# A change to a kernel

A Trainium2 kernel in Tile for eight cores. Each change is traced through the code before it is run; then its result is given, and at the end why.

## The inputs

From the reference program:

~~~python
kernel_name = 'mk_vit_tower_postln_d1_tok_img1024_r4_1adfb1'
~~~

The reference program's inputs, by name, type and shape, before any split over the cores:

~~~text
x: bfloat16 [64, 3, 96, 96]
L0_tok_ln1_g: bfloat16 [768]
L0_tok_ln1_b: bfloat16 [768]
L0_tok_W_proj: bfloat16 [768, 256]
L0_tok_b_proj: bfloat16 [256]
L0_tok_ln2_g: bfloat16 [256]
L0_tok_ln2_b: bfloat16 [256]
L0_tok_cls_token: bfloat16 [1, 1, 256]
L0_tok_pos_emb: bfloat16 [1, 37, 256]
L0_attn_Wq: bfloat16 [256, 256]
L0_attn_bq: bfloat16 [256]
L0_attn_Wk: bfloat16 [256, 256]
L0_attn_bk: bfloat16 [256]
L0_attn_Wv: bfloat16 [256, 256]
L0_attn_bv: bfloat16 [256]
L0_attn_Wo: bfloat16 [256, 256]
L0_attn_bo: bfloat16 [256]
L0_ffn_W_qkv: bfloat16 [256, 768]
L0_ffn_b_qkv: bfloat16 [768]
L0_ffn_W_gate: bfloat16 [256, 8]
L0_ffn_b_gate: bfloat16 [8]
L0_ffn_W_experts: bfloat16 [8, 256, 256]
L0_ffn_b_experts: bfloat16 [8, 256]
~~~

## The kernel

This version passes the check below.

~~~python
import numpy as np
import ml_dtypes
import concourse.bass as bass
import concourse.tile as tile
from concourse import mybir
BF = mybir.dt.bfloat16
F32 = mybir.dt.float32
ALU = mybir.AluOpType
ACT = mybir.ActivationFunctionType
AX = mybir.AxisListType
NWARM = 6
LAG = 5.0
def input_shard_spec():
    return {"x": (("core_a", "core_b", "hbm"), None, None, None)}
def _consts():
    c = np.zeros((128, 128 + 5 * 74), np.float32)
    c[:, :128] = np.eye(128)
    for u, base in enumerate((0, 64)):
        for j in range(37):
            c[base + j, 128 + (2 * u) * 74 + j] = 1.0
            c[base + j, 128 + (2 * u + 1) * 74 + 37 + j] = 1.0
    for j in range(74):
        c[j % 37, 128 + 4 * 74 + j] = 1.0
        c[37 + (j % 37 == 0), 128 + 4 * 74 + j] = 1.0
    return c.astype(ml_dtypes.bfloat16)
def kernel(tc, ins, outs):
    nc = tc.nc
    out = outs[0]
    V, S, P, T, Y = nc.vector, nc.scalar, nc.gpsimd, nc.tensor, nc.sync
    cst_d = nc.inline_tensor(_consts(), "cst_tab")
    from contextlib import ExitStack
    es = ExitStack()
    with es:
        W = es.enter_context(tc.sbuf_pool(name="wts", bufs=1))
        wk = es.enter_context(tc.sbuf_pool(name="work", bufs=2))
        ps = es.enter_context(tc.psum_pool(name="ps", bufs=4))
        def bank(q):
            return ps.tile([128, 512], F32, name=f"ps{q}", tag=f"ps{q}", bufs=4 - q)
        X3 = W.tile([72, 2, 1536], BF, name="X3")
        Wr = W.tile([128, 2, 3, 256], BF, name="Wr")
        g1 = W.tile([128, 6], BF, name="g1")
        b1 = W.tile([128, 6], BF, name="b1")
        cst = W.tile([128, 128 + 370], BF, name="cst")
        x = ins["x"]
        ones = W.tile([128, 128], BF, name="ones")
        V.memset(ones[:], 1.0)
        warm = W.tile([128, 512], BF, name="warm")
        V.memset(warm[:], 0.0)
        wb = bank(1)
        for _ in range(NWARM):
            T.matmul(wb[:], ones[:], warm[:], start=True, stop=True)
        GB = W.tile([128, 6, 96], BF, name="GB")
        V.memset(GB[:], 0.0)
        xv = x[:, :, :, :].rearrange("(q b) c (h ph) w -> q (b c h) (ph w)", q=2, ph=16)
        Y.dma_start(out=X3[:, 0, :], in_=xv[0])
        S.dma_start(out=cst[:], in_=cst_d[:, :])
        S.dma_start(out=Wr[:].rearrange("p f c e -> p f (c e)"),
                    in_=ins["L0_tok_W_proj"][:, :].rearrange("(f p c) e -> p f (c e)", f=2, c=3))
        S.preload_act_table_set("natural_log_exp_and_others")
        Y.dma_start(out=g1[:].rearrange("p (f c) -> p f c", f=2),
                    in_=ins["L0_tok_ln1_g"][:].rearrange("(f p c) -> p f c", f=2, c=3), allow_slow_non_contiguous=True)
        Y.dma_start(out=X3[:, 1, :], in_=xv[1])
        Y.dma_start(out=b1[:].rearrange("p (f c) -> p f c", f=2),
                    in_=ins["L0_tok_ln1_b"][:].rearrange("(f p c) -> p f c", f=2, c=3), allow_slow_non_contiguous=True)
        ident = cst[:, 0:128]
        sel = [cst[:, 128 + 74 * i:128 + 74 * (i + 1)] for i in range(4)]
        araw = []
        for n in ("Wq", "Wk", "Wv", "Wo"):
            t = W.tile([128, 2, 256], BF, name="raw" + n)
            Y.dma_start(out=t[:], in_=ins["L0_attn_" + n][:, :].rearrange("(o p) i -> p o i", p=128))
            araw.append(t)
        ROWS = W.tile([128, 4, 256], BF, name="ROWS")
        V.memset(ROWS[:], 0.0)
        bprow, bqrow, bq2row, borow = [ROWS[:, i, :] for i in range(4)]
        bgrow = W.tile([128, 8], BF, name="bgrow")
        V.memset(bgrow[:], 0.0)
        BE = W.tile([128, 256], BF, name="BE")
        V.memset(BE[:], 0.0)
        GPr = W.tile([39, 512], BF, name="GPr")
        V.memset(GPr[:], 0.0)
        P.dma_start(out=bprow[0:1], in_=ins["L0_tok_b_proj"][:].unsqueeze(0))
        P.dma_start(out=GPr[37:38, 0:256], in_=ins["L0_tok_ln2_g"][:].unsqueeze(0))
        P.dma_start(out=GPr[0:37, 256:512], in_=ins["L0_tok_pos_emb"][0])
        P.dma_start(out=GPr[37:38, 256:512], in_=ins["L0_tok_ln2_b"][:].unsqueeze(0))
        P.dma_start(out=GPr[38:39, 256:512], in_=ins["L0_tok_cls_token"][0])
        Y.dma_start(out=bqrow[0:1], in_=ins["L0_attn_bq"][:].unsqueeze(0))
        Y.dma_start(out=borow[0:1], in_=ins["L0_attn_bo"][:].unsqueeze(0))
        bvc = W.tile([128, 2], BF, name="bvc")
        Y.dma_start(out=bvc[:], in_=ins["L0_attn_bv"][:].rearrange("(o p) -> p o", p=128), allow_slow_non_contiguous=True)
        Wf = W.tile([128, 2, 768], BF, name="Wf")
        Y.dma_start(out=Wf[:], in_=ins["L0_ffn_W_qkv"][:, :].rearrange("(o p) i -> p o i", p=128))
        Y.dma_start(out=bq2row[0:1], in_=ins["L0_ffn_b_qkv"][0:256].unsqueeze(0))
        Wg = W.tile([128, 2, 8], BF, name="Wg")
        Y.dma_start(out=Wg[:], in_=ins["L0_ffn_W_gate"][:, :].rearrange("(o p) i -> p o i", p=128), allow_slow_non_contiguous=True)
        Y.dma_start(out=bgrow[0:1], in_=ins["L0_ffn_b_gate"][:].unsqueeze(0))
        Y.dma_start(out=BE[0:8, :], in_=ins["L0_ffn_b_experts"][:, :])
        Y.dma_start(out=BE[8:9, :], in_=ins["L0_ffn_b_qkv"][512:768].unsqueeze(0))
        We = W.tile([128, 8, 2, 256], BF, name="We")
        for e in range(0, 8, 2):
            Y.dma_start(out=We[:, e:e + 2].rearrange("p e o f -> p (e o) f"),
                        in_=ins["L0_ffn_W_experts"][e:e + 2].rearrange("e (o p) f -> p (e o) f", p=128))
        XT = [W.tile([128, 6, 2, 74], BF, name=f"XT{q}") for q in range(2)]
        for q in range(2):
            V.memset(XT[q][:, :, :, 0:74:37], 0.0)
        eps5 = W.tile([128, 1], F32, name="eps5")
        V.memset(eps5[:], 1e-5)
        R = W.tile([96, 4, 74], BF, name="R")
        P.memset(R[64:96], 1.0)
        e32 = W.tile([96, 96], BF, name="e32")
        P.memset(e32[:], 0.0)
        P.memset(e32[0:1, 32:33], 1.0)
        e32c = W.tile([96, 1], BF, name="e32c")
        P.memset(e32c[:], 0.0)
        P.memset(e32c[32:33, :], 1.0)
        g1f = W.tile([128, 6], F32, name="g1f")
        WqM = W.tile([128, 2, 4, 128], BF, name="WqM")
        P.memset(WqM[:], 0.0)
        def mask_cols(dst, par):
            return dst.rearrange("p (f two) (g r) -> p f two g r", two=2, r=32)[:, :, par, :, par * 16:par * 16 + 16]
        def head_cols(src, par):
            return src.rearrange("p (f g r) -> p f g r", f=2, r=32)[:, :, :, par * 16:par * 16 + 16]
        Wr6 = Wr[:].rearrange("p f c e -> p (f c) e")
        vps, epsvs = [None, None], [None, None]
        Wp = W.tile([128, 6, 256], BF, name="Wp")
        CB = W.tile([96, 256], BF, name="CB")
        Xw = [W.tile([72, 6, 256], BF, name=f"Xw{q}") for q in range(2)]
        SQ = [W.tile([128, 6, 148], BF, name=f"sq{q}") for q in range(2)]
        XF = [t[:].rearrange("p j u t -> p j (u t)") for t in XT]
        def x_windows(q):
            V.tensor_copy(Xw[q][:].rearrange("p w (a r) -> p w a r", a=16), X3[:, q, :].rearrange("p (a w r) -> p w a r", a=16, w=6))
        def x_transpose(q):
            tiles = []
            for f in range(2):
                t = bank(q)
                tb = t[:, 0:216].bitcast(BF)
                for w in range(6):
                    T.transpose(tb[:, w * 72:(w + 1) * 72], Xw[q][:, w, f * 128:(f + 1) * 128], ident[0:72, 0:72])
                tiles.append(tb)
            return tiles
        def x_evac(q, tiles):
            for f in range(2):
                src_ = tiles[f].rearrange("p (w b c h) -> p c b h w", w=6, b=4, c=3)
                dst_ = XT[q][:, 3 * f:3 * f + 3].rearrange("p c u (b t) -> p c (u b) t", b=2)[:, :, :, 1:37].rearrange("p c b (h w) -> p c b h w", w=6)
                (V.tensor_copy, S.copy)[f](dst_, src_)
            xa, sa = XF[q], SQ[q]
            V.tensor_tensor(sa[:, 0:3], xa[:, 0:3], xa[:, 0:3], op=ALU.mult)
            S.square(sa[:, 3:6], xa[:, 3:6])
        def x_sums(q):
            sp = bank(q)
            for k in range(2):
                for j in range(6):
                    T.matmul(sp[0:64, k * 148:(k + 1) * 148], ones[:, 0:64], (XF[q], SQ[q])[k][:, j, :],
                             start=(j == 0), stop=(j == 5))
            return sp
        def x_stats(q, sp):
            Rq = R[:, 2 * q:2 * q + 2, :].rearrange("p a b -> p (a b)")
            m2 = wk.tile([64, 148], F32, name="m2")
            S.activation(m2[:], sp[0:64, 0:148], ACT.Square, scale=1.0 / 768)
            V.tensor_scalar(Rq[0:32], sp[0:32, 0:148], 1.0 / 768, None, op0=ALU.mult)
            var = wk.tile([64, 148], F32, name="var")
            V.scalar_tensor_tensor(var[:], sp[0:64, 148:296], 1.0 / 768, m2[:], op0=ALU.mult, op1=ALU.subtract)
            lnv = wk.tile([64, 148], F32, name="lnv")
            S.activation(lnv[32:64], var[32:64], ACT.Ln, bias=eps5[32:64])
            S.activation(Rq[32:64], lnv[32:64], ACT.Exp, scale=0.5)
        def x_proj(q):
            vps[q] = vp = bank(q)
            for pr in range(2):
                for j in range(6):
                    T.matmul(vp[0:74, pr * 256:(pr + 1) * 256], XT[q][:, j, pr, :], Wp[:, j, :], start=(j == 0 and pr == 0), stop=False)
        def x_bias(q):
            vp = vps[q]
            for pr in range(2):
                T.matmul(vp[0:74, pr * 256:(pr + 1) * 256], R[:, 2 * q + pr, :], CB[:], start=False, stop=(pr == 1))
            stp = bank(q)
            for u in range(2):
                T.matmul(stp[0:74, u:u + 1], R[:, 2 * q + u, :], e32c[:], start=True, stop=True)
            epsv = wk.tile([74, 2], F32, name="epsv")
            S.activation(epsv[:], stp[0:74, 0:2], ACT.Square, scale=float(np.sqrt(1e-5)))
            epsvs[q] = epsv
        WkT = W.tile([128, 2, 256], BF, name="WkT")
        WvT = W.tile([128, 2, 256], BF, name="WvT")
        WoT = W.tile([128, 2, 256], BF, name="WoT")
        GP = W.tile([74, 512], BF, name="GP")
        G2, PB = GP[:, 0:256], GP[:, 256:512]
        boB = W.tile([74, 256], BF, name="boB")
        bvb = W.tile([128, 2, 74], BF, name="bvb")
        P.tensor_copy(bvb[:], bvc[:].unsqueeze(2).broadcast_to([128, 2, 74]))
        BQ = []
        for li, src in enumerate((bqrow, bq2row)):
            t = W.tile([128, 4, 128], BF, name=f"BQ{li}")
            P.memset(t[:], 0.0)
            for par in range(2):
                P.tensor_copy(mask_cols(t[:], par), head_cols(src, par))
            BQ.append(t)
        Wq2M = W.tile([128, 2, 4, 128], BF, name="Wq2M")
        P.memset(Wq2M[:], 0.0)
        for it in range(2):
            for par in range(2):
                P.tensor_copy(mask_cols(Wq2M[:, it], par), head_cols(Wf[:, it, 0:256], par))
        ones2 = W.tile([128, 148], BF, name="ones2")
        P.memset(ones2[:], 1.0)
        def prep_w(wi, q):
            pt = bank(q)
            ptb = pt[:, 0:256].bitcast(BF).rearrange("p (i o) -> p i o", i=2)
            for it in range(2):
                for o in range(2):
                    T.transpose(ptb[:, it, o * 128:(o + 1) * 128], araw[wi][:, o, it * 128:(it + 1) * 128], ident)
            if wi == 0:
                for it in range(2):
                    for par in range(2):
                        S.copy(mask_cols(WqM[:, it], par), head_cols(ptb[:, it], par))
            else:
                S.copy([None, WkT, WvT, WoT][wi][:], ptb)
        def prep_gp(q):
            gp = bank(q)
            T.matmul(gp[0:74, :], cst[0:39, 424:498], GPr[:], start=True, stop=True)
            S.copy(GP[:], gp[0:74, :])
        def prep_bo(q):
            pb = bank(q)
            for it in range(2):
                T.matmul(pb[0:74, 0:256], bvb[:, it, :], WoT[:, it, :], start=(it == 0), stop=False)
            T.matmul(pb[0:74, 0:256], ones[:, 0:74], borow[:], start=False, stop=True)
            S.copy(boB[:], pb[0:74, 0:256])
        ET = mybir.EngineType
        class LN:
            def __init__(self, dst, src, eps):
                self.dst, self.src, self.eps = dst, src, eps
            def stats(self):
                st = wk.tile([74, 2, 6], F32, name="st", bufs=4)
                self.mv = wk.tile([74, 2, 2], F32, name="mv", bufs=4)
                for u in range(2):
                    V.bn_stats(st[:, u], self.src[:, u])
                for u in range(2):
                    V.bn_aggr(self.mv[:, u], st[:, u])
            def rstd(self):
                mv = self.mv
                l = wk.tile([74, 2], F32, name="l", bufs=4)
                self.rs = rs = wk.tile([74, 2], F32, name="rs", bufs=4)
                if self.eps is None:
                    S.activation(l[:], mv[:, :, 1], ACT.Ln, bias=eps5[0:74])
                else:
                    V.tensor_tensor(l[:], mv[:, :, 1], self.eps, op=ALU.add)
                    S.activation(l[:], l[:], ACT.Ln)
                S.activation(rs[:], l[:], ACT.Exp, scale=-0.5)
            def apply(self):
                rs, mv = self.rs, self.mv
                nm = wk.tile([74, 1], F32, name="nmr", bufs=4)
                V.scalar_tensor_tensor(nm[:], mv[:, 1, 0:1], -1.0, rs[:, 1:2], op0=ALU.mult, op1=ALU.mult)
                V.tensor_scalar(self.dst[:, 0], self.src[:, 0], mv[:, 0, 0:1], rs[:, 0:1], op0=ALU.subtract, op1=ALU.mult)
                S.activation(self.dst[:, 1], self.src[:, 1], ACT.Identity, scale=rs[:, 1:2], bias=nm[:])
        def transpose_to(dst, src, q):
            t = bank(q)
            tb = t[:, 0:148].bitcast(BF).rearrange("p (u f q) -> p u f q", u=2, f=2)
            for u in range(2):
                for ft in range(2):
                    T.transpose(tb[:, u, ft, :], src[:, u, ft * 128:(ft + 1) * 128], ident[0:74, 0:74])
            S.copy(dst, tb)
        def pairs(t):
            return t[0:74].rearrange("p (u e) -> p u e", u=2)
        h_tm = W.tile([74, 4, 256], BF, name="h_tm")
        hres = W.tile([74, 4, 256], BF, name="hres")
        hT = W.tile([128, 4, 2, 74], BF, name="hT")
        h2 = W.tile([74, 4, 256], BF, name="h2")
        h2T = W.tile([128, 4, 2, 74], BF, name="h2T")
        fin = [W.tile([74, 512 + 8 * q], BF, name=f"fin{q}") for q in range(2)]
        P.memset(fin[1][:, 512:520], 0.0)
        RZ = [W.tile([128, 2, 2, 16], F32, name=f"RZ{q}") for q in range(2)]
        PAD = 32
        class Attn:
            def __init__(self, li, xT, wq, wk_, wv, bq):
                self.li, self.xT, self.wq, self.wk, self.wv, self.bq = li, xT, wq, wk_, wv, bq
                self.V = W.tile([128, 4, 16, 17], BF, name=f"V{li}")
                P.memset(self.V[:, :, :, 16:17], 1.0)
                self.Pt = []
                for q in range(2):
                    t = W.tile([128, 1184 + PAD], BF, name=f"Pt{li}{q}")
                    P.memset(t[:, 1184:], 1.0)
                    self.Pt.append(t)
                self.QK = [W.tile([128, 6, 2, 74], BF, name=f"QK{li}{q}") for q in range(2)]
                self.A = [[W.tile([128, 256], BF, name=f"A{li}{q}{a}") for a in range(2)] for q in range(2)]
                self.sb, self.bk = [None, None], [None, None]
            def qk(self, q, half):
                xq = self.xT[:, 2 * q:2 * q + 2]
                t = bank(q)
                for k in range(3):
                    o_ = t[:, k * 148:(k + 1) * 148].rearrange("p (u c) -> p u c", u=2)
                    s = 2 * half + k
                    if k < 2:
                        T.matmul(t[:, k * 148:(k + 1) * 148], self.bq[:, s, :], ones2[:], start=True, stop=False)
                    for it in range(2):
                        w_ = self.wq[:, it, s, :] if k < 2 else self.wk[:, it, half * 128:(half + 1) * 128]
                        T.matmul(o_, w_, xq[:, :, it, :], start=(it == 0 and k == 2), stop=(it == 1))
                (S.copy, V.tensor_copy)[half](self.QK[q][:, 3 * half:3 * half + 3].rearrange("p s u c -> p (s u c)"), t[:, 0:444])
            def v(self, q):
                xq = self.xT[:, 2 * q:2 * q + 2]
                t = bank(q)
                for u in range(2):
                    for it in range(2):
                        T.matmul(t[0:64, u * 256:(u + 1) * 256], xq[:, u, it, 0:64], self.wv[:, it, :], start=(it == 0), stop=(it == 1))
                    for it in range(2):
                        T.matmul(t[64:101, u * 256:(u + 1) * 256], xq[:, u, it, 37:74], self.wv[:, it, :], start=(it == 0), stop=(it == 1))
                S.copy(self.V[0:101, 2 * q:2 * q + 2, :, 0:16], t[0:101].rearrange("p (u h d) -> p u h d", u=2, h=16))
            def scores(self, q, ft, D=None):
                if ft == 0:
                    self.sb[q] = [bank(q) for _ in range(4)]
                sb, QK, last = self.sb[q], self.QK[q], D is None
                for i_ in (range(3), range(3, 4)):
                    for u, i in [(u, i) for u in range(2) for i in i_]:
                        r = slice(32 * i, 32 * i + 32)
                        c = slice((u * 2 + ft) * 74, (u * 2 + ft) * 74 + 74)
                        T.matmul(sb[i][0:64, c], QK[r, 3 * ft + 2, u, 0:64],
                                 QK[r, 3 * ft:3 * ft + 2, u, 0:37], start=True, stop=last, tile_position=(32 * i, 0))
                        if not last:
                            T.matmul(sb[i][0:64, c], ones[0:37, 0:64], D[i][0:37, c], start=False, stop=True, tile_position=(0, 0))
                        T.matmul(sb[i][64:101, c], QK[r, 3 * ft + 2, u, 37:74],
                                 QK[r, 3 * ft:3 * ft + 2, u, 37:74], start=True, stop=last, tile_position=(32 * i, 64))
                        if not last:
                            T.matmul(sb[i][64:101, c], ones[64:101, 0:37], D[i][64:101, c], start=False, stop=True, tile_position=(64, 64))
            def exps(self, q):
                for i in range(4):
                    S.activation(self.Pt[q][0:101, i * 296:(i + 1) * 296], self.sb[q][i][0:101, 0:296], ACT.Exp, scale=0.25)
            def row_max(self, q):
                QK, D = self.QK[q], []
                idq = wk.tile([128, 37], BF, name="idq", bufs=1)
                V.tensor_tensor(idq[:], ident[:, 0:37], ident[:, 64:101], op=ALU.add)
                for i in range(4):
                    r = slice(32 * i, 32 * i + 32)
                    t = bank(q)
                    for g in range(8):
                        u, ft, par = g // 4, (g // 2) % 2, g % 2
                        T.matmul(t[0:64, g * 37:(g + 1) * 37], QK[r, 3 * ft + par, u, 0:64],
                                 QK[r, 3 * ft + 2, u, 0:37], start=True, stop=True, tile_position=(32 * i, 0))
                        T.matmul(t[64:101, g * 37:(g + 1) * 37], QK[r, 3 * ft + par, u, 37:74],
                                 QK[r, 3 * ft + 2, u, 37:74], start=True, stop=True, tile_position=(32 * i, 64))
                    mx = wk.tile([128, 8], F32, name="mx")
                    V.tensor_reduce(mx[0:101], t[0:101, 0:296].rearrange("p (g k) -> p g k", g=8), axis=AX.X, op=ALU.max)
                    V.tensor_scalar(mx[0:101], mx[0:101], -1.0, None, op0=ALU.mult)
                    d = wk.tile([128, 296], BF, name=f"D{i}", bufs=1)
                    V.tensor_tensor(d[0:101].rearrange("p (g k) -> p g k", g=8), mx[0:101].unsqueeze(2).broadcast_to([101, 8, 37]),
                                    idq[0:101].unsqueeze(1).broadcast_to([101, 8, 37]), op=ALU.mult)
                    D.append(d)
                return D
            def pv(self, q):
                Pt = self.Pt[q]
                bk = self.bk[q] = [bank(q), bank(q)]
                for i in range(4):
                    for ft in range(2):
                        for par in range(2):
                            h = 8 * ft + 2 * i + par
                            for ab in range(2):
                                for u in range(2):
                                    kb, M = 64 * ab, (64, 37)[u]
                                    off = i * 296 + (u * 2 + ft) * 74 + par * 37
                                    T.matmul(bk[ab][64 * u:64 * u + M, h * 17:h * 17 + 17], Pt[kb:kb + 37, off:off + M],
                                             self.V[kb:kb + 37, 2 * q + u, h, :], start=True, stop=True, tile_position=(kb, 64 * u))
            def norm(self, q):
                for ab in range(2):
                    ov = self.bk[q][ab][:, 0:272].rearrange("p (h d) -> p h d", h=16)
                    rz = RZ[q][0:101, self.li, ab]
                    V.reciprocal(rz, ov[0:101, :, 16])
                    V.tensor_tensor(self.A[q][ab][0:101, :].rearrange("p (h d) -> p h d", h=16), ov[0:101, :, 0:16],
                                    rz.unsqueeze(2).broadcast_to([101, 16, 16]), op=ALU.mult)
        at1 = Attn(0, hT, WqM, WkT, WvT, BQ[0])
        at2 = Attn(1, h2T, Wq2M, Wf[:, :, 256:512], Wf[:, :, 512:768], BQ[1])
        Cs = [W.tile([74, 2, 128], BF, name=f"C{q}") for q in range(2)]
        for q in range(2):
            P.memset(Cs[q][:], 0.0)
            P.memset(Cs[q][:, :, 8:9], 1.0)
        class Stream:
            def __init__(self, q):
                self.q = q
                self.sl = slice(2 * q, 2 * q + 2)
                self.aT = W.tile([128, 2, 2, 74], BF, name=f"aT{q}")
                self.zn = W.tile([74, 2, 256], BF, name=f"zn{q}")
                self.xs = W.tile([128, 2, 8, 2, 74], BF, name=f"xs{q}")
                self.Cb = W.tile([128, 2, 9, 74], BF, name=f"Cb{q}")
            def e_stats(self):
                self.ln = LN(self.zn[:], pairs(vps[self.q]), epsvs[self.q][:])
                self.ln.stats()
            def ln_rstd(self):
                self.ln.rstd()
            def ln_apply(self):
                self.ln.apply()
            def e_h(self):
                zn, hq = self.zn, h_tm[:, self.sl, :]
                V.tensor_tensor(zn[:], zn[:], G2.unsqueeze(1).broadcast_to([74, 2, 256]), op=ALU.mult)
                V.tensor_tensor(hq, zn[:], PB.unsqueeze(1).broadcast_to([74, 2, 256]), op=ALU.add)
            def e_res(self):
                hq = h_tm[:, self.sl, :]
                P.tensor_tensor(hres[:, self.sl, :], hq, boB[:].unsqueeze(1).broadcast_to([74, 2, 256]), op=ALU.add)
            def e_T(self):
                transpose_to(hT[:, self.sl], h_tm[:, self.sl, :], self.q)
            def sel_T(self):
                q, A = self.q, at1.A[self.q]
                t = bank(q)
                tv = t[:, 0:296].rearrange("p (u f q) -> p u f q", u=2, f=2)
                for u in range(2):
                    for ft in range(2):
                        for ab in range(2):
                            T.matmul(tv[:, u, ft, :], A[ab][0:101, ft * 128:(ft + 1) * 128], sel[2 * u + ab][0:101], start=(ab == 0), stop=(ab == 1))
                S.copy(self.aT[:], tv)
            def res(self):
                self.r_ = bank(self.q)
                for u in range(2):
                    T.matmul(pairs(self.r_)[:, u], ident[0:74, 0:74], hres[:, 2 * self.q + u, :], start=(u == 0), stop=False)
            def wo(self):
                for u in range(2):
                    for it in range(2):
                        T.matmul(pairs(self.r_)[:, u], self.aT[:, u, it, :], WoT[:, it, :], start=False, stop=(u + it == 2))
                self.ln = LN(h2[:, self.sl, :], pairs(self.r_), None)
            def ln_stats(self):
                self.ln.stats()
            def h2_T(self):
                transpose_to(h2T[:, self.sl], h2[:, self.sl, :], self.q)
            def g_logits(self):
                q = self.q
                lg = bank(q)
                self.lv = lg[0:74, 0:16].rearrange("p (u e) -> p u e", u=2)
                for u in range(2):
                    for it in range(2):
                        T.matmul(self.lv[:, u], h2T[:, 2 * q + u, it, :], Wg[:, it, :], start=(it == 0), stop=False)
                    T.matmul(self.lv[:, u], ones[:, 0:74], bgrow[:], start=False, stop=True)
            def g_soft(self):
                lv = self.lv
                m8 = wk.tile([74, 2, 8], F32, name="m8")
                nm = wk.tile([74, 2], F32, name="nm")
                ex = wk.tile([74, 2, 8], F32, name="ex")
                sm = wk.tile([74, 2], F32, name="sm")
                em = wk.tile([74, 2, 8], F32, name="em")
                for u in range(2):
                    V.max(m8[:, u], lv[:, u])
                V.tensor_scalar(nm[:], m8[:, :, 0], -1.0, None, op0=ALU.mult)
                for u in range(2):
                    S.activation(ex[:, u], lv[:, u], ACT.Exp, bias=nm[:, u:u + 1], accum_out=sm[:, u:u + 1])
                self.m8, self.ex, self.sm, self.em = m8, ex, sm, em
            def g_comb(self):
                lv, m8, ex, sm, em = self.lv, self.m8, self.ex, self.sm, self.em
                V.reciprocal(sm[:], sm[:])
                for u in range(2):
                    V.scalar_tensor_tensor(em[:, u], lv[:, u], m8[:, u, 1:2], ex[:, u], op0=ALU.is_ge, op1=ALU.mult)
                for u in range(2):
                    V.tensor_scalar(Cs[self.q][:, u, 0:8], em[:, u], sm[:, u:u + 1], None, op0=ALU.mult)
            def g_bcast(self, u):
                C = Cs[self.q]
                cbp = [bank(self.q), bank(self.q)]
                for e in range(9):
                    w_ = C[:, u, e:e + 1].broadcast_to([74, 128]) if e < 8 else C[:, u]
                    T.matmul(cbp[e // 5][:, (e % 5) * 74:(e % 5 + 1) * 74], w_, ident[0:74, 0:74], start=True, stop=True)
                S.copy(self.Cb[:, u, 0:5], cbp[0][:, 0:370].rearrange("p (e c) -> p e c", e=5))
                S.copy(self.Cb[:, u, 5:9], cbp[1][:, 0:296].rearrange("p (e c) -> p e c", e=4))
            def g_xs(self, u):
                V.tensor_tensor(self.xs[:, u], self.Cb[:, u, 0:8].unsqueeze(2).broadcast_to([128, 8, 2, 74]),
                                h2T[:, 2 * self.q + u].unsqueeze(1).broadcast_to([128, 8, 2, 74]), op=ALU.mult)
            def check(self):
                q = self.q
                rz = RZ[q][0:101].rearrange("p l a h -> p (l a h)")
                big = wk.tile([128, 64], F32, name="big")
                bad = wk.tile([128, 64], BF, name="bad")
                P.tensor_scalar(big[0:101], rz, 1e-30, 1e30, op0=ALU.is_lt, op1=ALU.mult)
                P.tensor_tensor(bad[0:101], big[0:101], rz, op=ALU.add)
                t = bank(q)
                T.matmul(t[0:74, 0:64], ones[0:101, 0:74], bad[0:101], start=True, stop=True)
                m = wk.tile([74, 8], F32, name="m")
                V.max(m[:], t[0:74, 0:64])
                V.tensor_scalar(fin[1][:, 512 + q:513 + q], m[:, 0:1], 1e20, None, op0=ALU.is_ge)
            def again(self):
                self.safe(at1)
                self.res()
                self.sel_T()
                self.wo()
                self.ln_stats()
                self.ln_rstd()
                self.ln_apply()
                self.h2_T()
                self.safe(at2)
                self.g_logits()
                self.g_soft()
                self.g_comb()
                for u in range(2):
                    self.g_bcast(u)
                    self.g_xs(u)
                self.moe(0)
                self.moe(1)
                self.o_T()
                self.ln_stats()
                self.ln_rstd()
                self.ln_apply()
            def safe(self, a):
                q = self.q
                a.qk(q, 0)
                a.v(q)
                a.qk(q, 1)
                D = a.row_max(q)
                a.scores(q, 0, D)
                a.scores(q, 1, D)
                a.exps(q)
                a.pv(q)
                a.norm(q)
            def moe(self, ft):
                q = self.q
                if ft == 0:
                    self.xo = wk.tile([128, 2, 2, 74], BF, name="xo")
                fs = slice(ft * 128, (ft + 1) * 128)
                fm = bank(q)
                T.matmul(fm[:, 0:148], BE[:, fs], self.Cb[:, :, 8, :], start=True, stop=False)
                for e in range(8):
                    for it in range(2):
                        T.matmul(fm[:, 0:148], We[:, e, it, fs], self.xs[:, :, e, it, :], start=False, stop=False)
                for u in range(2):
                    for ab in range(2):
                        T.matmul(fm[:, u * 74:(u + 1) * 74], at2.A[q][ab][0:101, fs], sel[2 * u + ab][0:101], start=False, stop=(u + ab == 2))
                V.tensor_tensor(self.xo[:, :, ft, :], fm[:, 0:148].rearrange("p (u t) -> p u t", u=2), h2T[:, self.sl, ft, :], op=ALU.add)
            def o_T(self):
                r_ = bank(self.q)
                rb = r_[0:74, 0:256].bitcast(BF).rearrange("p (u e) -> p u e", u=2)
                for u in range(2):
                    for ft in range(2):
                        T.transpose(rb[:, u, ft * 128:(ft + 1) * 128], self.xo[:, u, ft, :], ident)
                self.ln = LN(fin[self.q][:, 0:512].rearrange("p (u e) -> p u e", u=2), rb, None)
        every = [W.tile([74, 8, 512 + 8 * q], BF, name=f"every{q}") for q in range(2)]
        ov = out[:, :, :].rearrange("(r a two) t e -> a (two t) r e", r=8, two=2)
        def gather(q):
            with tc.collective(replica_groups=[list(range(8))], shared_outs=[every[q][:]], sems=1) as cc:
                (recv,) = cc.sems
                inc = cc.remote_dma_broadcast_einops(every[q][:], fin[q][:], remote_sem=recv, repeat="R p f -> S p R f")
                cc.wait_inc(recv, inc, acquire=[every[q][:]])
            for u in range(2):
                (Y, (Y, S)[q])[u].dma_start(out=ov[2 * q + u], in_=every[q][:, :, u * 256:(u + 1) * 256])
        st = [Stream(q) for q in range(2)]
        def steps(q, t):
            s = st[q]
            L = []
            def add(dt, fn, *a):
                L.append((t + dt, q, fn, a))
            add(0.0, s.e_stats)
            add(1.0, s.ln_rstd)
            add(1.7, s.ln_apply)
            add(2.4, s.e_h)
            add(3.2, s.e_T)
            for a, b in ((at1, 4.1), (at2, 14.4)):
                add(b, a.qk, q, 0)
                add(b + 0.6, a.v, q)
                add(b + 1.1, a.qk, q, 1)
                add(b + 1.5, a.scores, q, 0)
                add(b + 1.9, a.scores, q, 1)
                add(b + 2.4, a.exps, q)
                add(b + 3.0, a.pv, q)
                add(b + 4.4, a.norm, q)
            add(5.5, s.e_res)
            add(8.4, s.res)
            add(9.5, s.sel_T)
            add(10.4, s.wo)
            add(11.2, s.ln_stats)
            add(12.2, s.ln_rstd)
            add(12.9, s.ln_apply)
            add(13.5, s.h2_T)
            add(14.5, s.g_logits)
            add(15.1, s.g_soft)
            add(15.9, s.g_comb)
            add(18.0, s.g_bcast, 0)
            add(18.1, s.g_bcast, 1)
            add(19.2, s.g_xs, 0)
            add(19.5, s.g_xs, 1)
            add(19.0, s.check)
            add(20.5, s.moe, 0)
            add(20.6, s.moe, 1)
            add(22.9, s.o_T)
            add(23.5, s.ln_stats)
            add(24.5, s.ln_rstd)
            add(25.2, s.ln_apply)
            add(25.8, gather, q)
            sl = slice(2 * q, 2 * q + 2)
            add(0.1, fill, XF[q][:, 0:3, :], 2)
            add(0.1, fill, SQ[q][:, 3:6, :], 2)
            add(0.1, fill, Wp[:, 0:2, :], 2)
            add(4.0, fill, hT[:, sl], 2)
            add(5.8, fill, at1.QK[q][:, 3:6], 2)
            add(7.0, fill, at1.Pt[q][0:101, 0:512], 2)
            add(7.0, fill, at1.Pt[q][0:101, 672:1184], 2)
            add(9.0, fill, at1.A[q][1][0:101, :], 3)
            add(10.0, fill, s.aT[:], 8)
            add(14.2, fill, h2T[:, sl], 2)
            add(16.0, fill, at2.QK[q][:, 3:6], 2)
            add(17.2, fill, at2.Pt[q][0:101, 0:512], 2)
            add(17.2, fill, at2.Pt[q][0:101, 672:1184], 2)
            if q == 0:
                add(18.9, fill, at2.A[q][1][0:101, :], 4)
                for u in range(2):
                    add(19.6, fill, s.xs[:, u, 0:3], 2)
            return L
        fl = ps.tile([128, 512], F32, name="fill", tag="fill", bufs=1)
        def fill(dep, n):
            k, f = dep.shape[0], dep.free_size()
            with tc.high_priority(-100000):
                for _ in range(n):
                    T.matmul(fl[:, 0:f], ones[0:k, :], dep, start=True, stop=True)
        with tc.manual_schedule(engines={ET.PE, ET.DVE, ET.Activation}):
            x_windows(0)
            t0 = x_transpose(0)
            S.copy(g1f[:], g1[:])
            x_evac(0, t0)
            x_windows(1)
            sp0 = x_sums(0)
            t1 = x_transpose(1)
            S.mul(GB[:, :, 0:1], g1[:].unsqueeze(2), -1.0)
            S.copy(GB[:, :, 32:33], b1[:].unsqueeze(2))
            x_stats(0, sp0)
            cb = bank(1)
            T.matmul(cb[0:96, 0:256], e32[:], bprow[0:96], start=True, stop=False)
            for j in range(6):
                V.tensor_scalar(Wp[:, j, :], Wr6[:, j, :], g1f[:, j:j + 1], None, op0=ALU.mult)
                T.matmul(cb[0:96, 0:256], GB[:, j, :], Wr6[:, j, :], start=False, stop=(j == 5))
            S.copy(CB[:], cb[0:96, 0:256])
            x_proj(0)
            x_evac(1, t1)
            x_bias(0)
            prep_gp(1)
            sp1 = x_sums(1)
            x_stats(1, sp1)
            x_proj(1)
            x_bias(1)
        L = steps(0, 0.0) + steps(1, LAG)
        L += [(1.2, 0, prep_w, (0, 0)), (1.8, 0, prep_w, (1, 0)), (3.3, 0, prep_w, (2, 0)), (5.0, 0, prep_w, (3, 1)), (5.2, 0, prep_bo, (1,))]
        for _, _, fn, a in sorted(L, key=lambda x: x[0]):
            fn(*a)
        flag = W.tile([1, 1], mybir.dt.int32, name="flag")
        V.tensor_reduce(flag[:], every[1][0:1, :, 512:514], axis=AX.XY, op=ALU.max)
        fl = nc.values_load(flag[:], min_val=0, max_val=1)
        with tc.If(fl == 1, preferred_fallthrough_block=False):
            for q in range(2):
                st[q].again()
            for q in range(2):
                gather(q)
~~~

## The check

Each version is built for the chip and then run in the instruction-level simulator with its race detector on. The run must end, and the outputs must be finite and agree with the reference within bounds. A version can fail by a data race, a semaphore race, a deadlock, NaN or inf, wrong values, a read of memory that it has not written, or a refusal by the build. The simulator fills memory that was never written with NaN and refuses most reads of bytes that still belong to an earlier tile. Tile gives a tile its slot at its first write; tiles of one tag take their slots in the order in which the code first writes them, while other ready work may be reordered; a deadlock over slots is found when the kernel is built.

## Change 1, to the kernel above

~~~diff
--- before.py
+++ after.py
@@ -35,7 +35,7 @@
         wk = es.enter_context(tc.sbuf_pool(name="work", bufs=2))
         ps = es.enter_context(tc.psum_pool(name="ps", bufs=4))
         def bank(q):
-            return ps.tile([128, 512], F32, name=f"ps{q}", tag=f"ps{q}", bufs=4 - q)
+            return ps.tile([128, 512], F32, name=f"ps{q}", tag=f"ps{q}", bufs=(3, 3, 1)[q])
         X3 = W.tile([72, 2, 1536], BF, name="X3")
         Wr = W.tile([128, 2, 3, 256], BF, name="Wr")
         g1 = W.tile([128, 6], BF, name="g1")
@@ -266,6 +266,12 @@
         P.memset(fin[1][:, 512:520], 0.0)
         RZ = [W.tile([128, 2, 2, 16], F32, name=f"RZ{q}") for q in range(2)]
         PAD = 32
+        half1 = W.tile([128, 101], BF, name="half1")
+        P.memset(half1[:], 0.0)
+        P.memset(half1[0:37, 0:64], 1.0)
+        P.memset(half1[64:101, 64:101], 1.0)
+        def order(later, earlier):
+            tc.add_manual_dep(later.ins, earlier.ins.name, mybir.DependencyInfo(mybir.DependencyClass.NoSync, mybir.DependencyReason.DATA), reason="psum bank")
         class Attn:
             def __init__(self, li, xT, wq, wk_, wv, bq):
                 self.li, self.xT, self.wq, self.wk, self.wv, self.bq = li, xT, wq, wk_, wv, bq
@@ -278,7 +284,7 @@
                     self.Pt.append(t)
                 self.QK = [W.tile([128, 6, 2, 74], BF, name=f"QK{li}{q}") for q in range(2)]
                 self.A = [[W.tile([128, 256], BF, name=f"A{li}{q}{a}") for a in range(2)] for q in range(2)]
-                self.sb, self.bk = [None, None], [None, None]
+                self.sb, self.bk, self.vb, self.s3 = [[None, None] for _ in range(4)]
             def qk(self, q, half):
                 xq = self.xT[:, 2 * q:2 * q + 2]
                 t = bank(q)
@@ -291,34 +297,58 @@
                         w_ = self.wq[:, it, s, :] if k < 2 else self.wk[:, it, half * 128:(half + 1) * 128]
                         T.matmul(o_, w_, xq[:, :, it, :], start=(it == 0 and k == 2), stop=(it == 1))
                 (S.copy, V.tensor_copy)[half](self.QK[q][:, 3 * half:3 * half + 3].rearrange("p s u c -> p (s u c)"), t[:, 0:444])
-            def v(self, q):
+            def v(self, q, u):
                 xq = self.xT[:, 2 * q:2 * q + 2]
-                t = bank(q)
-                for u in range(2):
-                    for it in range(2):
-                        T.matmul(t[0:64, u * 256:(u + 1) * 256], xq[:, u, it, 0:64], self.wv[:, it, :], start=(it == 0), stop=(it == 1))
-                    for it in range(2):
-                        T.matmul(t[64:101, u * 256:(u + 1) * 256], xq[:, u, it, 37:74], self.wv[:, it, :], start=(it == 0), stop=(it == 1))
-                S.copy(self.V[0:101, 2 * q:2 * q + 2, :, 0:16], t[0:101].rearrange("p (u h d) -> p u h d", u=2, h=16))
+                if u == 0:
+                    self.vb[q] = bank(2)
+                t, mm = self.vb[q], []
+                for it in range(2):
+                    mm.append(T.matmul(t[0:64, u * 256:(u + 1) * 256], xq[:, u, it, 0:64], self.wv[:, it, :], start=(it == 0), stop=(it == 1)))
+                for it in range(2):
+                    mm.append(T.matmul(t[64:101, u * 256:(u + 1) * 256], xq[:, u, it, 37:74], self.wv[:, it, :], start=(it == 0), stop=(it == 1)))
+                if u == 1:
+                    V.tensor_copy(self.V[0:101, 2 * q:2 * q + 2, :, 0:16], t[0:101].rearrange("p (u h d) -> p u h d", u=2, h=16))
+                return mm
+            @staticmethod
+            def place(i, u, ft):
+                return (i, (u * 2 + ft) * 74) if i < 3 else (ft, 296 + u * 74)
+            def score(self, q, i, u, ft, D):
+                sb, QK, last = self.sb[q], self.QK[q], D is None
+                r = slice(32 * i, 32 * i + 32)
+                b_, o_ = self.place(i, u, ft)
+                c = slice(o_, o_ + 74)
+                d = slice((u * 2 + ft) * 74, (u * 2 + ft) * 74 + 74)
+                mm = []
+                mm.append(T.matmul(sb[b_][0:64, c], QK[r, 3 * ft + 2, u, 0:64],
+                                   QK[r, 3 * ft:3 * ft + 2, u, 0:37], start=True, stop=last, tile_position=(32 * i, 0)))
+                if not last:
+                    mm.append(T.matmul(sb[b_][0:64, c], half1[:, 0:64], D[i][:, d], start=False, stop=True, tile_position=(0, 0)))
+                mm.append(T.matmul(sb[b_][64:101, c], QK[r, 3 * ft + 2, u, 37:74],
+                                   QK[r, 3 * ft:3 * ft + 2, u, 37:74], start=True, stop=last, tile_position=(32 * i, 64)))
+                if not last:
+                    mm.append(T.matmul(sb[b_][64:101, c], half1[:, 64:101], D[i][:, d], start=False, stop=True, tile_position=(0, 64)))
+                return mm
             def scores(self, q, ft, D=None):
                 if ft == 0:
-                    self.sb[q] = [bank(q) for _ in range(4)]
-                sb, QK, last = self.sb[q], self.QK[q], D is None
-                for i_ in (range(3), range(3, 4)):
-                    for u, i in [(u, i) for u in range(2) for i in i_]:
-                        r = slice(32 * i, 32 * i + 32)
-                        c = slice((u * 2 + ft) * 74, (u * 2 + ft) * 74 + 74)
-                        T.matmul(sb[i][0:64, c], QK[r, 3 * ft + 2, u, 0:64],
-                                 QK[r, 3 * ft:3 * ft + 2, u, 0:37], start=True, stop=last, tile_position=(32 * i, 0))
-                        if not last:
-                            T.matmul(sb[i][0:64, c], ones[0:37, 0:64], D[i][0:37, c], start=False, stop=True, tile_position=(0, 0))
-                        T.matmul(sb[i][64:101, c], QK[r, 3 * ft + 2, u, 37:74],
-                                 QK[r, 3 * ft:3 * ft + 2, u, 37:74], start=True, stop=last, tile_position=(32 * i, 64))
-                        if not last:
-                            T.matmul(sb[i][64:101, c], ones[64:101, 0:37], D[i][64:101, c], start=False, stop=True, tile_position=(64, 64))
+                    self.sb[q] = [bank(q) for _ in range(3)]
+                    self.s3[q] = []
+                for u in range(2):
+                    for i in range(3):
+                        self.s3[q] += self.score(q, i, u, ft, D)
+            def scores_v(self, q, D=None):
+                mid = self.v(q, 1)
+                for m in mid:
+                    for p_ in self.s3[q]:
+                        order(m, p_)
+                for ft in range(2):
+                    for u in range(2):
+                        for s_ in self.score(q, 3, u, ft, D):
+                            for m in mid:
+                                order(s_, m)
             def exps(self, q):
-                for i in range(4):
-                    S.activation(self.Pt[q][0:101, i * 296:(i + 1) * 296], self.sb[q][i][0:101, 0:296], ACT.Exp, scale=0.25)
+                for b_ in (2, 0, 1):
+                    n = 444 if b_ < 2 else 296
+                    S.activation(self.Pt[q][0:101, b_ * 444:b_ * 444 + n], self.sb[q][b_][0:101, 0:n], ACT.Exp, scale=0.25)
             def row_max(self, q):
                 QK, D = self.QK[q], []
                 idq = wk.tile([128, 37], BF, name="idq", bufs=1)
@@ -336,6 +366,7 @@
                     V.tensor_reduce(mx[0:101], t[0:101, 0:296].rearrange("p (g k) -> p g k", g=8), axis=AX.X, op=ALU.max)
                     V.tensor_scalar(mx[0:101], mx[0:101], -1.0, None, op0=ALU.mult)
                     d = wk.tile([128, 296], BF, name=f"D{i}", bufs=1)
+                    P.memset(d[:], 0.0)
                     V.tensor_tensor(d[0:101].rearrange("p (g k) -> p g k", g=8), mx[0:101].unsqueeze(2).broadcast_to([101, 8, 37]),
                                     idq[0:101].unsqueeze(1).broadcast_to([101, 8, 37]), op=ALU.mult)
                     D.append(d)
@@ -350,7 +381,8 @@
                             for ab in range(2):
                                 for u in range(2):
                                     kb, M = 64 * ab, (64, 37)[u]
-                                    off = i * 296 + (u * 2 + ft) * 74 + par * 37
+                                    b_, o_ = self.place(i, u, ft)
+                                    off = b_ * 444 + o_ + par * 37
                                     T.matmul(bk[ab][64 * u:64 * u + M, h * 17:h * 17 + 17], Pt[kb:kb + 37, off:off + M],
                                              self.V[kb:kb + 37, 2 * q + u, h, :], start=True, stop=True, tile_position=(kb, 64 * u))
             def norm(self, q):
@@ -414,7 +446,7 @@
                 transpose_to(h2T[:, self.sl], h2[:, self.sl, :], self.q)
             def g_logits(self):
                 q = self.q
-                lg = bank(q)
+                lg = bank(2)
                 self.lv = lg[0:74, 0:16].rearrange("p (u e) -> p u e", u=2)
                 for u in range(2):
                     for it in range(2):
@@ -442,12 +474,12 @@
                     V.tensor_scalar(Cs[self.q][:, u, 0:8], em[:, u], sm[:, u:u + 1], None, op0=ALU.mult)
             def g_bcast(self, u):
                 C = Cs[self.q]
-                cbp = [bank(self.q), bank(self.q)]
-                for e in range(9):
-                    w_ = C[:, u, e:e + 1].broadcast_to([74, 128]) if e < 8 else C[:, u]
-                    T.matmul(cbp[e // 5][:, (e % 5) * 74:(e % 5 + 1) * 74], w_, ident[0:74, 0:74], start=True, stop=True)
-                S.copy(self.Cb[:, u, 0:5], cbp[0][:, 0:370].rearrange("p (e c) -> p e c", e=5))
-                S.copy(self.Cb[:, u, 5:9], cbp[1][:, 0:296].rearrange("p (e c) -> p e c", e=4))
+                for es in (range(0, 5), range(5, 9)):
+                    cbp = bank(2)
+                    for e in es:
+                        w_ = C[:, u, e:e + 1].broadcast_to([74, 128]) if e < 8 else C[:, u]
+                        T.matmul(cbp[:, (e % 5) * 74:(e % 5 + 1) * 74], w_, ident[0:74, 0:74], start=True, stop=True)
+                    S.copy(self.Cb[:, u, es[0]:es[-1] + 1], cbp[:, 0:len(es) * 74].rearrange("p (e c) -> p e c", c=74))
             def g_xs(self, u):
                 V.tensor_tensor(self.xs[:, u], self.Cb[:, u, 0:8].unsqueeze(2).broadcast_to([128, 8, 2, 74]),
                                 h2T[:, 2 * self.q + u].unsqueeze(1).broadcast_to([128, 8, 2, 74]), op=ALU.mult)
@@ -479,8 +511,8 @@
                 for u in range(2):
                     self.g_bcast(u)
                     self.g_xs(u)
-                self.moe(0)
-                self.moe(1)
+                self.moe()
+                self.moe_sum()
                 self.o_T()
                 self.ln_stats()
                 self.ln_rstd()
@@ -488,34 +520,42 @@
             def safe(self, a):
                 q = self.q
                 a.qk(q, 0)
-                a.v(q)
+                a.v(q, 0)
                 a.qk(q, 1)
                 D = a.row_max(q)
                 a.scores(q, 0, D)
                 a.scores(q, 1, D)
+                a.scores_v(q, D)
                 a.exps(q)
                 a.pv(q)
                 a.norm(q)
-            def moe(self, ft):
+            def moe(self):
                 q = self.q
-                if ft == 0:
-                    self.xo = wk.tile([128, 2, 2, 74], BF, name="xo")
-                fs = slice(ft * 128, (ft + 1) * 128)
-                fm = bank(q)
-                T.matmul(fm[:, 0:148], BE[:, fs], self.Cb[:, :, 8, :], start=True, stop=False)
+                self.fm = fm = bank(q)
+                for ft in range(2):
+                    fs = slice(ft * 128, (ft + 1) * 128)
+                    T.matmul(fm[:, ft * 148:(ft + 1) * 148], BE[:, fs], self.Cb[:, :, 8, :], start=(ft == 0), stop=False)
                 for e in range(8):
                     for it in range(2):
-                        T.matmul(fm[:, 0:148], We[:, e, it, fs], self.xs[:, :, e, it, :], start=False, stop=False)
-                for u in range(2):
-                    for ab in range(2):
-                        T.matmul(fm[:, u * 74:(u + 1) * 74], at2.A[q][ab][0:101, fs], sel[2 * u + ab][0:101], start=False, stop=(u + ab == 2))
-                V.tensor_tensor(self.xo[:, :, ft, :], fm[:, 0:148].rearrange("p (u t) -> p u t", u=2), h2T[:, self.sl, ft, :], op=ALU.add)
+                        for ft in range(2):
+                            fs = slice(ft * 128, (ft + 1) * 128)
+                            T.matmul(fm[:, ft * 148:(ft + 1) * 148], We[:, e, it, fs], self.xs[:, :, e, it, :], start=False, stop=False)
+            def moe_sum(self):
+                q, fm = self.q, self.fm
+                self.xo = wk.tile([128, 2, 2, 74], BF, name="xo")
+                for u in range(2):
+                    for ft in range(2):
+                        fs = slice(ft * 128, (ft + 1) * 128)
+                        for ab in range(2):
+                            T.matmul(fm[:, (ft * 2 + u) * 74:(ft * 2 + u + 1) * 74], at2.A[q][ab][0:101, fs], sel[2 * u + ab][0:101],
+                                     start=False, stop=(u + ft + ab == 3))
+                V.tensor_tensor(self.xo[:], fm[:, 0:296].rearrange("p (f u t) -> p f u t", f=2, u=2), h2T[:, self.sl].rearrange("p u f t -> p f u t"), op=ALU.add)
             def o_T(self):
                 r_ = bank(self.q)
                 rb = r_[0:74, 0:256].bitcast(BF).rearrange("p (u e) -> p u e", u=2)
                 for u in range(2):
                     for ft in range(2):
-                        T.transpose(rb[:, u, ft * 128:(ft + 1) * 128], self.xo[:, u, ft, :], ident)
+                        T.transpose(rb[:, u, ft * 128:(ft + 1) * 128], self.xo[:, ft, u, :], ident)
                 self.ln = LN(fin[self.q][:, 0:512].rearrange("p (u e) -> p u e", u=2), rb, None)
         every = [W.tile([74, 8, 512 + 8 * q], BF, name=f"every{q}") for q in range(2)]
         ov = out[:, :, :].rearrange("(r a two) t e -> a (two t) r e", r=8, two=2)
@@ -539,10 +579,11 @@
             add(3.2, s.e_T)
             for a, b in ((at1, 4.1), (at2, 14.4)):
                 add(b, a.qk, q, 0)
-                add(b + 0.6, a.v, q)
-                add(b + 1.1, a.qk, q, 1)
+                add(b + 0.6, a.qk, q, 1)
+                add(b + 1.1, a.v, q, 0)
                 add(b + 1.5, a.scores, q, 0)
                 add(b + 1.9, a.scores, q, 1)
+                add(b + 2.0, a.scores_v, q)
                 add(b + 2.4, a.exps, q)
                 add(b + 3.0, a.pv, q)
                 add(b + 4.4, a.norm, q)
@@ -557,13 +598,13 @@
             add(14.5, s.g_logits)
             add(15.1, s.g_soft)
             add(15.9, s.g_comb)
-            add(18.0, s.g_bcast, 0)
-            add(18.1, s.g_bcast, 1)
-            add(19.2, s.g_xs, 0)
-            add(19.5, s.g_xs, 1)
+            add(16.2, s.g_bcast, 0)
+            add(16.3, s.g_xs, 0)
+            add(16.4, s.g_bcast, 1)
+            add(16.5, s.g_xs, 1)
             add(19.0, s.check)
-            add(20.5, s.moe, 0)
-            add(20.6, s.moe, 1)
+            add(17.5, s.moe)
+            add(20.6, s.moe_sum)
             add(22.9, s.o_T)
             add(23.5, s.ln_stats)
             add(24.5, s.ln_rstd)
~~~

### Trace

1. The diff, hunk by hunk.
 - `bank(q)`: bufs become `(3, 3, 1)[q]`; tag `ps0` loses a bank and a new tag `ps2` has one.
 - `half1` [128,101] BF and the helper `order` (a NoSync manual edge).
 - `Attn`: new lists `vb`, `s3`; `v` split by `u`, on `ps2`, with its copy moved to `V`.
 - `place`, `score`, `scores`, `scores_v`: three score banks instead of four. Row group 3 goes to columns 296:444 of banks 0 and 1.
 - `exps`, `pv`: `Pt` addressed in blocks of 444.
 - `row_max`: `P.memset(d[:], 0.0)`.
 - `g_logits`, `g_bcast`: move to `ps2`.
 - `moe` and `moe_sum`: both `ft` halves in one bank; `xo` becomes (f, u).
 - `again`, `safe`, `steps`: calls and times.

2. PSUM total. ps0 3 + ps1 3 + ps2 1 + fill 1 = 8 banks, and each tile is [128,512] F32, exactly 2 KiB per partition. The old sum was 4+3+1 = 8. It fits. `half1` adds about 202 bytes of SBUF per partition, a small growth.

3. Prelude on ps0 with three slots, under `manual_schedule`. `x_transpose(0)` takes two, `x_evac(0, t0)` reads them, and `sp0` takes the third. `vp` and `stp` of stream 0 come after the evacuation and reuse the two transpose slots. Nothing there needs a fourth. ps1 keeps three, so `wb`, `t1` (two) and `cb` proceed as printed; the warm-up has no reader and `wb` closes early.

4. Is each score column written before `exps` reads it? `place(i,u,ft)` for i=0: (u*2+ft)*74 = 0, 74, 148, 222, so 0:296 of bank 0. For i=3: bank `ft`, columns 296 and 370, so 296:444. Banks 0 and 1 are full to 444 and bank 2 to 296, matching `n = 444 if b_ < 2 else 296`. Rows 0:64 and 64:101 are both written. In `Pt` the blocks are 0:444, 444:888, 888:1184, which add up to 1184.

5. `pv` offsets: `b_ * 444 + o_ + par * 37`. First trip: i=0, u=0, ft=0, par=0 gives 0:64. Middle: i=3, u=0, ft=1, par=1 gives 444+296+37 = 777, ending at 841. The furthest u=0 read is i=2, ft=1, par=1: 888+74+37+64 = 1063. Last u=1: 888+222+37+37 = 1184. All are inside written columns. The 27 extra output rows at u=0 were already extra in the old layout.

6. Do two row tiles collide in one bank? Row group 0 writes bank 0 and row group 3 also writes bank 0 (likewise 1 and 3 in bank 1). The Trainium skill's PSUM page says different row tiles may not access one bank at once, with an error or silently wrong sums otherwise. The separation is `mid = self.v(q, 1)`: four K=128 matmuls at columns 0:64 and 64:101, which occupy every row group over both column ranges. `order(m, p_)` places each after all 24 entries of `s3` (both `ft`, since `scores(q, 1)` runs first), and `order(s_, m)` places each row-group-3 score after all four. The TensorE page says MATMULs start and complete in program order, so a NoSync edge on that queue suffices. The edge's direction: the later instruction is passed as the object and the earlier by name, which fits an edge recorded on the dependent. Closed.

7. `start=True` for row group 3 clears the written bits of a whole bank × quadrants, including columns 0:296. The bits go but not the data, and every normal score is a single complete matmul, so nothing is lost. `v(q,1)` with `start=True` likewise clears bits of the finished u=0 half of `vb` and leaves its data.

8. Slot order on `ps2` with one buffer, stream 0, second attention: `g_logits` 14.5, `v(q,0)` 15.5, `g_comb` 15.9, `g_bcast(0)` 16.2, `scores_v` 16.4, `g_bcast(1)` 16.4. Could this be a cycle? `vb` is first written in code before `g_comb` makes the last read of `lv`. `g_comb` needs only `g_soft` and the logits, none of which needs `vb`, so it can be scheduled ahead. Next, `g_bcast(0)` needs `vb` freed, which needs the `V.tensor_copy` in `scores_v`, written later in code. That copy needs `v(q,1)`, which needs `s3`, which needs `QK` and three ps0 banks.

9. Can those three ps0 banks depend on `g_bcast`? Before the 15.9 scores, the ps0 tiles from `r_` on are `r_` (last read by `ln_apply` at 12.9), the `sel_T` tile, the `h2_T` tile and two `qk` tiles, all read by work not using ps2's later tiles. `lg` no longer sits in ps0. `fm` of `moe` (17.5) follows scores and `pv` in first-write order. So the graph is lg → g_comb → vb → copy → cbp → cbp → cbp → cbp, without a cycle. This block lies outside `manual_schedule`, so ready work may pass blocked work. In stream 1 `g_logits` is at 19.5, after all four broadcast tiles of stream 0; first attentions use ps2 at 5.2–6.1 and 10.2–11.1, apart.

10. ps0 later: `pv` takes two, `fm` the third and holds it to 20.6. `check` at 19.0 needs a fourth tile, but `norm` at 18.8 has released the `bk` pair. First attention: `bk` pair, then `r_` at 8.4, then `norm` at 8.5 frees two before `sel_T`. No wait comes back on itself.

11. `moe` flags. ft=0 with `start=True`, M=128, clears the bank; ft=1's first matmul has `start=False`, finds clear bits on columns 148:296 and overwrites. Later ones add. No other start hits that bank while it is held. `moe_sum` columns (ft*2+u)*74 equal ft*148+u*74, matching the `[:, :, e, it, :]` order (u, t). `stop` falls at u=ft=ab=1, the last. The add views `fm` as (f u t) and permutes `h2T` to `p f u t`; `o_T` reads `xo[:, ft, u, :]`. Layouts agree.

12. `g_bcast`: e 0..4 to columns 0:370, e 5..8 to 0:296; `es` is local to the function. `Cb[:, u, 0:5]` and `5:9` are filled before `g_xs` and `moe` read them. `Cs` is set by `g_comb` at 15.9, before 16.2.

13. Engine legality: the `V` copy reads PSUM [0:101] and writes SBUF; `P.memset` touches SBUF only. The rare path reads `D[i][:, d]` on all 128 rows; rows 101:128 come from the new memset and `half1` is zeroed whole first. Its ones at [0:37, 0:64] and [64:101, 64:101] reproduce the two old sums, and K=128 also spans all row groups between the two score tiles. `row_max` uses one ps bank at a time, freed by the reduce. In `safe`, `vb` frees at `scores_v` before `g_logits`.

14. Weighing. The riskiest new access is row group 3 writing into banks 0 and 1, closed by the `order` edges around `v(q, 1)`. Next comes the single `ps2` slot, closed by the acyclic chain in steps 8 and 9. What stays open is how the scheduler combines manual edges with the slot waits, whose code is not printed. No fault was found, so the forecast is a pass.

Verdict before the run: it passes the check (chance of passing: 80 in 100).

### Result

The version failed with a data race.

~~~text
concourse.bass_interp.WorkerRaceCondition: Worker process crashed during simulation: 1 (exit code 1), 2 (exit code 1), 3 (exit code 1), 4 (exit code 1), 5 (exit code 1), 6 (exit code 1), 7 (exit code 1), 8 (exit code 1)
Worker 1 raised bass_rust.PsumBankConflict: PSUM bank conflict (core 0): PE WRITE(ps0_512) and the earlier PE WRITE(ps0_512) both use PSUM bank 5, partitions 0-31, and nothing orders them: the earlier instruction is PE instruction #328 and engine PE is only synchronized with PE instructions through #276. PSUM collision: two Tensor Engine matmuls from different row tiles (stationary operands at SBUF partitions 0 and 96, tiling mode 32x64) write the same PSUM bank quadrant (partitions 0-63 and 0-63) without ordering. The PE array runs different row tiles of one tiling mode concurrently; on trn2  [cut]
Prior Instruction I-535 :  PE Matmult out=[dt.float32@ps0_512_set+222:[[512, 64], [1, 74]]] in=[dt.bfloat16@QK00_232_set+518:[[888, 32], [148, 2], [1, 37]], dt.bfloat16@QK00_232_set+814:[[888, 32], [1, 64]]] start_tensor_calc=True stop_tensor_calc=True tile_size=(32, 64) tile_position=(0, 0) ldweights=False  layer=timed_kernel
Current Instruction I-551 :  PE Matmult out=[dt.float32@ps0_512_set+296:[[512, 64], [1, 74]]] in=[dt.bfloat16@QK00_232_set+85248:[[888, 32], [148, 2], [1, 37]], dt.bfloat16@QK00_232_set+85544:[[888, 32], [1, 64]]] start_tensor_calc=True stop_tensor_calc=True tile_size=(32, 64) tile_position=(96, 0) ldweights=False  layer=timed_kernel
Prior Instruction Traceback:
File "kernel.py", line 666, in kernel
fn(*a)
File "kernel.py", line 337, in scores
self.s3[q] += self.score(q, i, u, ft, D)
File "kernel.py", line 322, in score
mm.append(T.matmul(sb[b_][0:64, c], QK[r, 3 * ft + 2, u, 0:64],
Current Instruction Traceback
~~~

## Trying a fix

The message sets I-535, PE #328, against I-551 in `ps0_512`. I-535 writes from column 222 with stationary rows from 0: `score` with i=0, u=1, ft=1. I-551 writes from 296 with rows from 96: i=3, u=0, ft=0, which `place` puts into bank 0. PE is synchronized only through #276. The change shares the bank and relies on `order`, whose edges are NoSync: they fix queue places, but make nothing wait until row group 0 has finished. `mid` writes another tile, and the run shows that its place between them does not count as a wait. The message is cut after "on trn2". Bank 1 has the same slip between groups 1 and 3. A repair that leaves these row tiles in one bank needs a completed wait or an explicit drain between them; reading columns 0:296 on ACT before group 3 supplies the wait without a fourth bank. Both attentions, both streams and `safe` use `scores_v`.

~~~diff
--- before.py
+++ after.py
@@ -337,4 +337,6 @@
                         self.s3[q] += self.score(q, i, u, ft, D)
             def scores_v(self, q, D=None):
+                for b_ in (0, 1, 2):
+                    S.activation(self.Pt[q][0:101, b_ * 444:b_ * 444 + 296], self.sb[q][b_][0:101, 0:296], ACT.Exp, scale=0.25)
                 mid = self.v(q, 1)
                 for m in mid:
@@ -347,7 +349,6 @@
                                 order(s_, m)
             def exps(self, q):
-                for b_ in (2, 0, 1):
-                    n = 444 if b_ < 2 else 296
-                    S.activation(self.Pt[q][0:101, b_ * 444:b_ * 444 + n], self.sb[q][b_][0:101, 0:n], ACT.Exp, scale=0.25)
+                for b_ in range(2):
+                    S.activation(self.Pt[q][0:101, b_ * 444 + 296:(b_ + 1) * 444], self.sb[q][b_][0:101, 296:444], ACT.Exp, scale=0.25)
             def row_max(self, q):
                 QK, D = self.QK[q], []
~~~

Each early exponential waits for its bank's first row group. Tile serializes two engines in one bank even at disjoint columns, so the group 3 matmul waits for ACT and, through it, for the earlier matmuls. Three pieces of 296 and two of 148 still fill 1184 columns of `Pt`. No slot is added, and `vb` does not depend on the exponentials, so no cycle appears. The risk is bank tracking narrower than expected, or another fault hidden so far. Chance of passing: 80 in 100.

The patched version passed the check.

The pass confirms that a completed wait closes the reported pair; the patched version was not run on a chip. The patch cures the fault. Row group 3 in banks 0 and 1 now waits for ACT's reads there, and five activations stand in place of three. The edges through `mid` stay, though the reported pair no longer needs them. The message does not print where `mid` ran; that it lay between the two matmuls is read from the `order` edges. No run is shown to have entered `safe`.

## Why change 1 failed

The deciding rule is the one in the Trainium skill's PSUM page: different row tiles may not access one bank at once, and software has to keep them apart. A NoSync edge gives a place in the PE queue and no wait on completion, with or without full-array matmuls between.

Before the change, `sb[i]` gave each row group its own bank, so these lines needed no wait.

For a chip: the PSUM page measured error 1004 for two TensorE writes from different row tiles of one tiling mode into one bank × quadrant; it gives no measurement with full-array matmuls between them.

The trace in hindsight. Step 6 went wrong. It found the exact pair, then closed it with "MATMULs start and complete in program order, so a NoSync edge on that queue suffices". Completion order is not absence of overlap: the TensorE page shows matmuls of different row groups starting about 4 ns apart and running together while still ending in order. Tile gives two TensorE accesses to one bank of one tile queue order only. The printed `mybir.DependencyClass.NoSync` in `order` shows that no wait was created. The patched version gets its wait from another engine's read of the shared bank.

Step 14 ranked this place as riskiest, but rested on the same closure. Step 13's remark that K=128 "spans all row groups between the two score tiles" leans on the same assumption for the rare path.

To carry over. When a change packs matmuls of different row tiles of one tiling mode into one quadrant of one PSUM bank, look for a wait on the earlier tile's completion or an explicit drain; a NoSync edge or PE queue order, even with full-array matmuls between, did not satisfy the checker here.
